# A change to a kernel

A Trainium2 kernel in raw Bass. Each change is traced through the code before it is run; then its result is given, and at the end why.

## The inputs

The reference program's inputs, by name, type and shape:

~~~text
x: float32 [16, 256, 256]
ctx_1024: float32 [16, 120, 256]
L0_attn_norm1_w: float32 [256]
L0_attn_norm2_w: float32 [256]
L0_attn_conv_w: float32 [256, 4]
L0_attn_conv_b: float32 [256]
L0_attn_wq: float32 [256, 256]
L0_attn_wk: float32 [256, 256]
L0_attn_wv: float32 [256, 256]
L0_attn_wb: float32 [256, 16]
L0_attn_wa: float32 [256, 16]
L0_attn_wo: float32 [256, 256]
L0_attn_wg: float32 [256, 691]
L0_attn_wu: float32 [256, 691]
L0_attn_wd: float32 [691, 256]
L0_xattn_Wq: float32 [256, 256]
L0_xattn_bq: float32 [256]
L0_xattn_Wk: float32 [256, 256]
L0_xattn_bk: float32 [256]
L0_xattn_Wv: float32 [256, 256]
L0_xattn_bv: float32 [256]
L0_xattn_Wo: float32 [256, 256]
L0_xattn_bo: float32 [256]
L0_ffn_Wr: float32 [256, 8]
L0_ffn_br: float32 [8]
L0_ffn_W1: float32 [8, 256, 1024]
L0_ffn_b1: float32 [8, 1024]
L0_ffn_W2: float32 [8, 1024, 512]
L0_ffn_b2: float32 [8, 512]
L0_ffn_W3: float32 [8, 512, 256]
L0_ffn_b3: float32 [8, 256]
~~~

## The kernel

This version passes the check below. Parts that the changes do not touch are left out, as marked.

~~~python
import math
from contextlib import ExitStack
from functools import partial
import concourse.bass as bass
from concourse import mybir
F32 = mybir.dt.float32
I32 = mybir.dt.int32
U32 = mybir.dt.uint32
ALU = mybir.AluOpType
ACT = mybir.ActivationFunctionType
AX = mybir.AxisListType.X
P = 128
NB, T, D = 16, 256, 256
G = D // P
J = T // P
JB, TB = J, P
R, Q, V = 8, 4, 4
CHUNKS = TB // R
H, HD = 16, 16
KC = 4
INNER = int(D * 2.7)
IC = -(-INNER // P)
ILAST = INNER - (IC - 1) * P
CTX = 120
NE, F1, F2 = 8, 4 * D, 2 * D
NTOK = NB * T
TILES = NTOK // P
SLOTS = (NTOK + NE * (P - 1)) // P
REGION = NTOK + P
XROW = D + 4
WBUFS = 3
WSIZES = (G * F1, F1 // P * F2, F2 // P * D, F1, F2, D)
WPARTS = tuple(sum(WSIZES[:i]) for i in range(len(WSIZES)))
# ... lines 34 to 40 stand in the diff
        body(*(None if n is None else (n, n % 2, n // 2) for n in items))
    def looped(i, c):
        c += base
        return i * 2 + c, c % 2, i + c // 2
    loops = (count - first - after) // 2
    for step in range(first):
        at(step)
    with eng.Fori(0, loops) as i:
        for u in range(2):
# ... lines 50 to 55 stand in the diff
    names = "abcdef"[:len(dims)]
    return flat.rearrange(f"p ({' '.join(names)}) -> p {' '.join(names)}", **dict(zip(names, dims)))
def column(vec):
    return vec.rearrange("(g p) -> p g", p=P)
def row(vec, parts=P):
    return vec.rearrange("(o n) -> o n", o=1).to_broadcast([parts, vec.shape[0]])
def scan_state(arena, sem):
    s = {n: shaped(arena(math.prod(dims)), dims) for n, dims in (
        ("q", (2, TB, HD)), ("k", (2, TB, HD)),
        ("vo", (2, HD, TB)),
        ("gate", (JB, 2, 2, TB)),
        ("nab", (JB, 2, TB)),
        ("S", (2, R, HD, HD)),
        ("kn", (2, R, HD)),
        ("sk", (2, V, HD, HD + 1)),
        ("w", (2, HD)), ("outer", (2, HD, HD)), ("so", (2, Q, HD, HD)))}
    for n in ("kn_done", "v_done", "sk_done", "w_done", "outer_done", "S_done", "o_out"):
        s[n] = sem("s_" + n)
    for n in ("S_read", "o_fold", "o_done"):
        s[n] = [sem(f"s_{n}{h}") for h in range(2)]
    return s
def next_keys(nc, s, jb, t, u, n):
    nc.vector.tensor_tensor(s["kn"][:, :, u:u + n], s["k"][:, :, bass.ds(t, n)],
                            s["nab"][:, jb, :, bass.ds(t, n)].rearrange("p h (t o) -> p h t o", o=1).to_broadcast([P, 2, n, HD]),
                            ALU.mult).then_inc(s["kn_done"], 1)
def next_values(nc, s, jb, vo, t, u, n):
    nc.vector.tensor_tensor(s["sk"][:, :, u:u + n, :, HD], vo[:, :, :, bass.ds(t, n)].rearrange("p h d t -> p h t d"),
                            s["gate"][:, jb, :, 0, bass.ds(t, n)].rearrange("p h (t o) -> p h t o", o=1).to_broadcast([P, 2, n, HD]),
                            ALU.mult).then_inc(s["v_done"], 1)
def scan_start(nc, s, jb, vo):
    next_keys(nc, s, jb, 0, 0, R)
    next_values(nc, s, jb, vo, 0, 0, V)
def scan_step(nc, dve, s, jb, vo, c, u, last=False):
    g = c + jb * CHUNKS
    t = c * R + u
    n = lambda h: g * (2 * R) + (2 * u + h + 1)
    first = isinstance(c, int) and c == 0
    keys = jb * (2 * CHUNKS - 1) + c * 2
    values = jb * (4 * CHUNKS - 1) + c * 4
    before, now = s["S"][:, :, (u - 1) % R], s["S"][:, :, u]
    for h in range(2):
        dve.wait_ge(s["S_done"], n(h))
        if h == 0 and u % 4 == 0:
            dve.wait_ge(s["kn_done"], keys + (1 if u or first else 0))
        nc.vector.tensor_tensor(s["sk"][:, h, u % V, :, 0:HD], before[:, h], s["kn"][:, h, u:u + 1].to_broadcast([P, HD, HD]),
                                ALU.mult).then_inc(s["sk_done"], 1)
    for h in range(2):
        dve.wait_ge(s["sk_done"], n(h))
        if h == 0 and u % 2 == 0:
            dve.wait_ge(s["v_done"], values + (max(u // 2, 1) if first else u // 2))
        nc.vector.tensor_reduce(s["w"][:, h], s["sk"][:, h, u % V], AX, ALU.add).then_inc(s["w_done"], 1)
    for h in range(2):
        dve.wait_ge(s["w_done"], n(h))
        nc.vector.tensor_tensor(s["outer"][:, h], s["w"][:, h].rearrange("p (v o) -> p v o", o=1).to_broadcast([P, HD, HD]),
                                s["k"][:, h, bass.ds(t, 1)].to_broadcast([P, HD, HD]), ALU.mult).then_inc(s["outer_done"], 1)
    if u % 2 and not (last and u > V):
        next_values(nc, s, jb, vo, t + (V - 1), (u - 1) % V, 2)
    if u % 4 == 3 and not last:
        next_keys(nc, s, jb, t + (R - 3), u - 3, 4)
    for h in range(2):
        dve.wait_ge(s["outer_done"], n(h))
        if u % Q == 0:
            dve.wait_ge(s["S_read"][h], g * (R // Q) + (u // Q + 1))
        nc.vector.scalar_tensor_tensor(now[:, h], before[:, h], s["gate"][:, jb, h, 1, bass.ds(t, 1)], s["outer"][:, h],
                                       ALU.mult, ALU.add).then_inc(s["S_done"], 1)
def scan_chunk(nc, dve, s, jb, vo, c, last=False):
    for u in range(R):
        scan_step(nc, dve, s, jb, vo, c, u, last)
def read_out(nc, pool, s, jb, vo, c, z, h):
    g = c + jb * CHUNKS
    done = g * (R // Q) + z
    now = bass.ds(c * R + z * Q, Q)
    pool.wait_ge(s["S_done"], g * (2 * R) + (2 + 2 * (z * Q + Q - 1) + h + 1))
    pool.wait_ge(s["o_done"][h], done + 1)
    x = s["so"][:, h]
    nc.gpsimd.tensor_tensor(x, s["S"][:, h, z * Q:(z + 1) * Q],
                            s["q"][:, h, now].rearrange("p t (o d) -> p t o d", o=1).to_broadcast([P, Q, HD, HD]),
                            ALU.mult).then_inc(s["S_read"][h], 1)
    pool.wait_ge(s["S_read"][h], done + 3)
    for f, half in enumerate((8, 4, 2)):
        nc.gpsimd.tensor_tensor(x[:, :, :, 0:half], x[:, :, :, 0:half], x[:, :, :, half:2 * half], ALU.add).then_inc(s["o_fold"][h], 1)
        pool.wait_ge(s["o_fold"][h], done * 3 + (f + 1))
    nc.gpsimd.tensor_tensor(vo[:, h, :, now].rearrange("p v t -> p t v"), x[:, :, :, 0], x[:, :, :, 1],
                            ALU.add).then_inc(s["o_done"][h], 1)
def store_o(sp, s, k, jb, vo):
    for h in range(2):
        sp.wait_ge(s["o_done"][h], 1 + (jb + 1) * (TB // Q))
        sp.dma_start(k["o"][jb, h * (NB // 4):(h + 1) * (NB // 4)].rearrange("m g q (h d) t -> (m g q h) d t", d=HD), vo[:, h]).then_inc(s["o_out"], 16)
def front_and_scan(nc, sem, w, k, s, arena):
    ident = k["ident"]
    with ExitStack() as ctx:
        sb = lambda n, shape, d=F32: ctx.enter_context(nc.sbuf_tensor("f_" + n, shape, d))
        ps = lambda n, shape: ctx.enter_context(nc.psum_tensor("f_" + n, shape, F32))
        wqkv = sb("wqkv", [P, 3, G, D])
        wba = sb("wba", [P, G, 48])
        n1 = sb("n1", [P, G])
        cw, cb = sb("cw", [P, G, KC]), sb("cb", [P, G])
        xt = sb("xt", [P, 2, 2, D])
        ss, ms, rstd = (sb(n, [P, 2, 2]) for n in ("ss", "ms", "rstd"))
        xn = sb("xn", [P, 2, 2, D])
# ... lines 156 to 161 stand in the diff
        raw_q, raw_k, vo = (sb(n, [P, 2, HD, TB]) for n in ("raw_q", "raw_k", "vo"))
        values = [vo, s["vo"]]
# ... lines 164 to 170 stand in the diff
        ct, cT = sb("ct", [CTX, 2, D]), sb("cT", [P, 2, G, CTX])
        kE = shaped(arena(2 * G * 2 * CTX), (2, G, 2, CTX))
# ... lines 173 to 183 stand in the diff
            sem("f_" + n) for n in ("ss_done", "ms_done", "rstd_done", "xn_done", "T_done", "tail_done", "xT_done", "conv_done",
                                    "xc_done", "proj_done", "evac_done"))
        raw_in = {n: [sem(f"f_raw_in_{n}{h}") for h in range(2)] for n in "kqv"}
        gate_in = [sem(f"f_gate_in{h}") for h in range(2)]
        gate_done, nab_done, sq_done, fold_done, root_done, rn_done, norm_done = (
            sem("f_" + n) for n in ("gate_done", "nab_done", "sq_done", "fold_done", "root_done", "rn_done",
                                    "norm_done"))
        cT_done, cT_out, k_done, v_done, kE_done, vP_done = (
            sem("f_" + n) for n in ("cT_done", "cT_out", "k_done", "v_done", "kE_done", "vP_done"))
        M = NB // 2
        NSMALL, NW = 4, 5
        SETUPS = 12
        TAPS = KC * G
        block = ctx.enter_context(nc.Block())
        @block.sync
        def _(sp):
            def load_rows(jb):
                def load(a):
                    n, s, m = a
                    if since(n, 2):
                        sp.wait_ge(xn_done, (n - 1) * 2)
                    sp.dma_start(xt[:, s], w["x"].rearrange("(m q) (j p) f -> j m p q f", q=2, p=P)[jb, bass.ds(n - jb * M, 1)]
                                 .rearrange("m p q f -> p (m q) f")).then_inc(x_in[s], 16)
                pipeline(sp, M, 1, load, base=jb * M)
            def load_raw(jb, h):
# ... lines 209 to 211 left out
                for i in range(2):
                    sp.dma_start(s["gate"][:, jb, h, i], half(k["gates"][jb, i]).rearrange("m g q h t -> (m g q h) t")).then_inc(gate_in[h], 16)
                if jb:
                    sp.wait_ge(norm_done, 4 * jb)
                for i, name, dst in ((1, "k", raw_k), (0, "q", raw_q), (2, "v", values[jb])):
                    sp.wait_ge(out[i], 16 * pairs)
                    sp.dma_start(dst[:, h], half(k["qkv"][jb, i]).rearrange("m g q (h d) t -> (m g q h) d t", d=HD)).then_inc(raw_in[name][h], 16)
            load_rows(0)
# ... lines 220 to 225 stand in the diff
                    if since(n, 2):
                        sp.wait_ge(cT_done, n - 1)
                    sp.dma_start(ct[:, slot], w["ctx_1024"][bass.ds(n, 1)].rearrange("o c f -> c (o f)")).then_inc(ct_in[slot], 16)
                if c:
                    n, slot, m = c
                    sp.wait_ge(kE_done, (n + 1) * 2 * G)
                    sp.dma_start(k["kE"][bass.ds(n, 1)].rearrange("o p x -> p (o x)"), kE[:, slot].rearrange("p g a c -> p (g a c)")).then_inc(kv_out[slot], 16)
                    sp.wait_ge(vP_done, (n + 1) * 2)
                    sp.dma_start(k["vP"][bass.ds(n, 1)].rearrange("o p x -> p (o x)"), vP[:, slot].rearrange("c h a d -> c (h a d)")).then_inc(kv_out[slot], 16)
            pipeline(sp, NB, 3, contexts)
# ... lines 236 to 239 left out
            store_o(sp, s, k, 0, values[0])
            sp.wait_ge(s["o_out"], 32)
        @block.gpsimd
        def _(pool):
            nc.gpsimd.memset(wba[:], 0.0).then_inc(set_up, 1)
            nc.gpsimd.memset(ident[:], 0.0).then_inc(zeroed, 1)
            nc.gpsimd.memset(k["exponent"][:], -0.5).then_inc(set_up, 1)
            nc.gpsimd.memset(k["eps"][:, 0], D * RMS_EPS).then_inc(set_up, 1)
            nc.gpsimd.memset(k["eps"][:, 1], LN_EPS).then_inc(set_up, 1)
            nc.gpsimd.memset(xT[:], 0.0).then_inc(set_up, 1)
            nc.gpsimd.memset(alpha_bias[:], GATE_BIAS).then_inc(set_up, 1)
            nc.gpsimd.memset(len_eps[:], RMS_EPS).then_inc(set_up, 1)
            nc.gpsimd.memset(ones[:], 1.0).then_inc(set_up, 1)
            nc.gpsimd.memset(vP[:], 0.0).then_inc(set_up, 1)
            nc.gpsimd.iota(number[:], [[0, 1]], base=0, channel_multiplier=1).then_inc(set_up, 1)
            nc.gpsimd.memset(s["S"][:, :, R - 1], 0.0).then_inc(set_up, 1)
            pool.wait_ge(zeroed, 1)
            nc.gpsimd.affine_select(out=ident[:], in_=ident[:], compare_op=ALU.not_equal, fill=1.0, base=0,
                                    pattern=[[-1, P]], channel_multiplier=1).then_inc(set_up, 1)
            pool.wait_ge(set_up, SETUPS)
            def inverse_rms(a):
                if a:
                    n, slot, m = a
                    pool.wait_ge(ss_done, (n + 1) * 2)
                    nc.gpsimd.tensor_tensor(ms[:, slot], ss[:, slot], k["eps"][:, 0], ALU.add).then_inc(ms_done, 1)
                    pool.wait_ge(ms_done, n + 1)
                    nc.gpsimd.tensor_tensor(rstd[:, slot], ms[:, slot], k["exponent"][:], ALU.pow).then_inc(rstd_done, 1)
            pipeline(pool, M, 1, inverse_rms)
            for h in range(2):
                pool.sem_inc(s["S_read"][h], 2)
                pool.sem_inc(s["o_done"][h], 1)
            pool.wait_ge(norm_done, 4)
# ... lines 272 to 282 left out
            with pool.Fori(M, CHUNKS) as c:
                outputs(c)
        @block.vector
        def _(dve):
            dve.wait_ge(set_up, SETUPS)
            nc.vector.tensor_scalar(bit[:], number[:], HD.bit_length() - 1, 1, ALU.logical_shift_right, ALU.bitwise_and).then_inc(parity_done, 1)
            dve.wait_ge(parity_done, 1)
            nc.vector.tensor_copy(parity[:, 1:2], bit[:]).then_inc(parity_done, 1)
            dve.wait_ge(parity_done, 2)
            nc.vector.tensor_scalar(parity[:, 0:1], parity[:, 1:2], -1.0, 1.0, ALU.mult, ALU.add).then_inc(parity_done, 1)
            dve.wait_ge(small_in, 16 * NSMALL)
            nc.vector.tensor_scalar(n1[:], n1[:], float(D) ** 0.5, None, ALU.mult).then_inc(n1_scaled, 1)
            def step(a, b):
                if a:
                    n, slot, m = a
                    dve.wait_ge(rstd_done, n + 1)
                    if since(n, 2):
                        dve.wait_ge(T_done, n - 1)
                    for q in range(2):
                        nc.vector.tensor_scalar(xn[:, slot, q], xt[:, slot, q], rstd[:, slot, q:q + 1], None, ALU.mult).then_inc(xn_done, 1)
                if b:
                    n, slot, m = b
                    dve.wait_ge(xT_done, (n + 1) * G)
                    if since(n, 1):
                        dve.wait_ge(xc_done, n)
                    for c in range(KC):
                        for g in range(G):
                            src = xT[:, slot, g, :, c:c + TB]
                            if c == 0:
                                ins = nc.vector.tensor_scalar(acc[:, g], src, cw[:, g, 0:1], cb[:, g:g + 1], ALU.mult, ALU.add)
                            else:
                                dve.wait_ge(conv_done, n * TAPS + ((c - 1) * G + g + 1))
                                ins = nc.vector.scalar_tensor_tensor(acc[:, g], src, cw[:, g, c:c + 1], acc[:, g], ALU.mult, ALU.add)
# ... lines 316 to 327 stand in the diff
                        if half < 8:
                            dve.wait_ge(fold_done, folds)
# ... lines 330 to 352 stand in the diff
            dve.wait_ge(nab_done, 2)
# ... lines 354 to 378 stand in the diff
            dve.wait_ge(nab_done, 4)
            dve.wait_ge(norm_done, 8)
            scan_start(nc, s, 1, values[1])
        @block.scalar
        def _(act):
            with nc.allow_non_contiguous_dma(reason="small vectors"):
                act.dma_start(n1[:], column(w["L0_attn_norm1_w"])).then_inc(small_in, 16)
# ... lines 386 to 402 stand in the diff
                    act.wait_ge(x_in[slot], m * 16 + 16)
                    if since(n, 2):
                        act.wait_ge(T_done, n - 1)
                    for q in range(2):
# ... lines 407 to 418 stand in the diff
                    n, slot, m = a
                    act.wait_ge(T_done, n + 1)
                    if since(n, 2):
                        act.wait_ge(conv_done, (n - 1) * TAPS)
                    pair = bass.ds(n - jb * M, 1)
                    if jb:
                        nc.scalar.activation(xT[:, slot, :, :, 0:KC - 1], tail[:, pair].rearrange("p m g q t -> p (m g) q t"), ACT.Copy).then_inc(halo_done, 1)
                    for g in range(G):
                        nc.scalar.activation(xT[:, slot, g, :, KC - 1:], pT[:, g], ACT.Copy, scale=n1[:, g:g + 1]).then_inc(xT_done, 1)
                        if not jb:
                            nc.scalar.activation(tail[:, pair, g].rearrange("p m q t -> p (m q) t"), pT[:, g, :, TB - KC + 1:], ACT.Copy,
                                                 scale=n1[:, g:g + 1]).then_inc(tail_done, 1)
                if c:
                    projected(jb, c, 2)
                    gates(jb, c)
            def projected(jb, c, i):
                n, slot, m = c
# ... lines 436 to 438 left out
                nc.scalar.activation(st[:, i], pp[:, i], ACT.Copy).then_inc(evac_done, 1)
# ... lines 440 to 442 left out
            def gates(jb, c):
                n, slot, m = c
                act.wait_ge(proj_done, n * 4 + 4)
                if since(n, 1):
                    act.wait_ge(out[3], n * 64)
                nc.scalar.activation(bst[:].rearrange("p q t -> p (q t)"), pp[0:48, 3, 0], ACT.Copy).then_inc(evac_done, 1)
                act.wait_ge(evac_done, n * 4 + 4)
                for i in range(2):
                    for g in range(G):
                        act.dma_start(k["gates"][jb, i, bass.ds(n - jb * M, 1), g].rearrange("m q h t -> h (m q) t"),
# ... lines 453 to 472 stand in the diff
                if a:
                    n, slot, m = a
                    act.wait_ge(cT_done, n + 1)
                    if since(n, 2):
                        act.wait_ge(v_done, n - 1)
                    nc.scalar.activation(cT[:, slot], pc[:], ACT.Copy).then_inc(cT_out, 1)
                if b:
                    n, slot, m = b
                    act.wait_ge(k_done, n + 1)
                    if since(n, 2):
                        act.wait_ge(kv_out[slot], m * 32)
                    for g in range(G):
                        for p in range(2):
                            nc.scalar.activation(kE[:, slot, g, p], pk[:, g], ACT.Identity, bias=bkp[:, g, p:p + 1],
                                                 scale=parity[:, p:p + 1]).then_inc(kE_done, 1)
                    act.wait_ge(v_done, n + 1)
                    for p in range(2):
                        nc.scalar.activation(vP[:, slot, :, p, p * HD:(p + 1) * HD],
# ... lines 491 to 503 stand in the diff
                    if since(n, 1):
                        pe.wait_ge(xT_done, n * G)
                        if not jb:
                            pe.wait_ge(tail_done, n * G)
                    for q in range(2):
# ... lines 509 to 521 stand in the diff
                        pe.wait_ge(evac_done, n * 4 + (i - 3))
                    if i < 3:
                        for go in range(G):
                            for g in range(G):
                                ins = nc.tensor.matmul(pp[:, i, go], wqkv[:, i, g, go * P:(go + 1) * P], x(g),
                                                       start=(g == 0), stop=(g == G - 1))
                    else:
                        for g in range(G):
                            ins = nc.tensor.matmul(pp[0:48, i, 0], wba[:, g], x(g), start=(g == 0), stop=(g == G - 1))
                    ins.then_inc(proj_done, 1)
# ... lines 532 to 538 stand in the diff
                    pe.wait_ge(ct_in[slot], m * 16 + 16)
                    if since(n, 1):
                        pe.wait_ge(cT_out, n)
                    for g in range(G):
                        ins = nc.tensor.transpose(pc[:, g], ct[:, slot, g * P:(g + 1) * P], ident[0:CTX, 0:CTX])
                    ins.then_inc(cT_done, 1)
                if b:
                    n, slot, m = b
# ... lines 547 to 549 left out
                    for go in range(G):
                        for g in range(G):
                            ins = nc.tensor.matmul(pk[:, go], wk[:, g, go * P:(go + 1) * P], cT[:, slot, g], start=(g == 0), stop=(g == G - 1))
# ... lines 553 to 555 left out
                    for g in range(G):
                        nc.tensor.matmul(pv[0:CTX], cT[:, slot, g], wv[:, g], start=(g == 0), stop=False)
                    nc.tensor.matmul(pv[0:CTX], ones[:], bv[:], start=False, stop=True).then_inc(v_done, 1)
            pipeline(pe, NB, 2, keys_values)
def scan_and_post(nc, sem, w, k, s, arena):
    ident, before, ones, total = k["ident"], k["before"], k["ones"], k["total"]
    SCALE = HD ** -0.5
    M, STAGES = NB // 2, "abfcde"
# ... lines 564 to 567 left out
    with ExitStack() as ctx:
        sb = lambda n, shape, d=F32: ctx.enter_context(nc.sbuf_tensor("p_" + n, shape, d))
        ps = lambda n, shape: ctx.enter_context(nc.psum_tensor("p_" + n, shape, F32))
        w_mix, wg, wu, wd = sb("w_mix", [P, G, D]), sb("wg", [P, G, INNER]), sb("wu", [P, G, INNER]), sb("wd", [P, IC, D])
# ... lines 572 to 575 left out
        oT, xt, h, hn, r, x1 = (sb(n, [P, 2, D]) for n in ("oT", "xt", "h", "hn", "r", "x1"))
        xh, kept = sb("xh", [P, 2, D]), sb("kept", [P, 2, D])
        hT, x1T, qT, aT, x2T = (sb(n, [P, G, 2 * P]) for n in ("hT", "x1T", "qT", "aT", "x2T"))
        ss, ms, rstd = (sb(n, [P, 2]) for n in ("ss", "ms", "rstd"))
        gate, prod = sb("gate", [P, 2, 2 * P]), sb("prod", [P, IC, 2 * P])
# ... lines 581 to 592 left out
        py = ps("py", [P, 2, D])
# ... lines 594 to 599 left out
        w_in, set_up, scaled, o_in, x_in, k_in, v_in = (
            sem("p_" + n) for n in ("w_in", "set_up", "scaled", "o_in", "x_in", "k_in", "v_in"))
        (mix_done, h_done, ss_done, ms_done, rstd_done, hn_done, T_done, hT_done, xh_done, kept_done) = (
            sem("p_" + n) for n in ("mix_done", "h_done", "ss_done", "ms_done", "rstd_done", "hn_done", "T_done", "hT_done", "xh_done",
                                    "kept_done"))
        (gu_done, gate_done, prod_done, down_done, r_done, st_done, mv_done, ve_done, rs_done, x1_done) = (
            sem("p_" + n) for n in ("gu_done", "gate_done", "prod_done", "down_done", "r_done", "st_done", "mv_done",
                                    "ve_done", "rs_done", "x1_done"))
        (x1T_done, x1T_out, xb_done, q_done, q_out, score_done, max_done, exp_done, rec_done, norm_done) = (
            sem("p_" + n) for n in ("x1T_done", "x1T_out", "xb_done", "q_done", "q_out", "score_done", "max_done", "exp_done",
                                    "rec_done", "norm_done"))
# ... lines 611 to 620 left out
        NW = 6 + 6
# ... lines 622 to 696 left out
        def _(pool):
# ... lines 698 to 739 left out
            def step(jb, step):
                on, a, b, f, c, d, e = at(jb, step)
                parts = [(x, z, h) for x in chunks(jb, step) for z in range(R // Q) for h in range(2)]
                first = 2 if len(parts) > 4 else 0
                def outputs(some):
                    for x, z, h in some:
                        read_out(nc, pool, s, 1, s["vo"], x, z, h)
                outputs(parts[:first])
                if "e" in on:
                    send(e)
                outputs(parts[first:first + 1])
                if "f" in on:
                    inverse_std(f, mv, mv_done, ve, ve_done, rs, rs_done)
                if "c" in on:
                    biased(c)
                outputs(parts[first + 1:first + 2])
                if "d" in on:
                    inverse_std(d, mv2, mv2_done, ve2, ve2_done, rs2, rs2_done)
                if "a" in on:
                    inverse_rms(a)
                    doubled(a)
                outputs(parts[first + 2:])
# ... lines 762 to 771 left out
        def _(dve):
# ... lines 773 to 817 left out
            def normalise(n, q):
                dve.wait_ge(rec_done, n * 2 + (q + 1))
                nc.vector.tensor_tensor(pr[:, q], pr[:, q], rc[:, q].rearrange("p (h o) -> p h o", o=1).to_broadcast([P, H, CTX]),
                                        ALU.mult).then_inc(norm_done, 1)
# ... lines 822 to 938 left out
        def _(act):
# ... lines 940 to 959 left out
            def normalise(n, q):
                act.wait_ge(rec_done, n * 2 + (q + 1))
                for head in range(H):
                    ins = nc.scalar.activation(pr[:, q, head], pr[:, q, head], ACT.Copy, scale=rc[:, q, head:head + 1])
                ins.then_inc(norm_done, 1)
# ... lines 965 to 1039 left out
        def _(pe):
# ... lines 1041 to 1071 left out
            def queries(c):
# ... lines 1073 to 1101 left out
            def values(d):
# ... lines 1103 to 1111 left out
            def count(e):
# ... lines 1113 to 1202 left out
def load_expert(sp, w, k, e):
    wt, w_in = k["wt"], k["w_in"]
# ... lines 1205 to 1212 left out
    for i, (dst, src, c) in enumerate(pieces):
# ... lines 1214 to 1216 left out
def dispatch(nc, sem, w, k):
# ... lines 1218 to 1220 left out
    with ExitStack() as ctx:
        sb = lambda n, s, d=F32: ctx.enter_context(nc.sbuf_tensor("d_" + n, s, d))
        sums = ctx.enter_context(nc.psum_tensor("d_sums", [P, NE], F32))
# ... lines 1224 to 1234 left out
        def close(eng, some):
            eng.wait_ge(ends, 2)
            for e in some:
                after = eng.value_load(row_end[0:1, e:e + 1], min_val=0, max_val=NE * REGION - P)
# ... lines 1239 to 1250 left out
        def _(dve):
# ... lines 1252 to 1263 left out
            while d < NE:
                dve.wait_ge(tables, m)
                src, dst = upto[(m - 3) % 2], upto[(m - 2) % 2]
# ... lines 1267 to 1296 left out
def experts(nc, sem, w, k, out):
    ident, wt, w_in = k["ident"], k["wt"], k["w_in"]
    C1, C2, HALF = F1 // P, F2 // P, F1 // 2
    W1_AT, W2_AT, W3_AT, B1_AT, B2_AT, B3_AT = WPARTS
    with ExitStack() as ctx:
        sb = lambda n, s, d=F32: ctx.enter_context(nc.sbuf_tensor("e_" + n, s, d))
        ps = lambda n, s: ctx.enter_context(nc.psum_tensor("e_" + n, s, F32))
        xt = sb("xt", [P, 2, XROW])
        token = sb("token", [P, 2, 1], U32)
        xb = sb("xb", [P, 2, D])
        xT = sb("xT", [P, G, P])
# ... lines 1308 to 1321 left out
        py = ps("py", [P, D])
# ... lines 1323 to 1343 left out
            def step(a, b):
                if a:
                    n, s, m = a
                    at = weights(pool, n)
                    pool.wait_ge(w_in, loads(pool, n))
                    pool.wait_ge(x_in[s], m * 16 + 16)
                    if since(n, 2):
                        pool.wait_ge(r_done, n)
                    pool.sem_inc(k["carry"], 1)
                    nc.gpsimd.tensor_tensor(xb[:, s], xt[:, s, 0:D], wt[:, bass.ds(at + B3_AT, D)], ALU.add).then_inc(xb_done, 1)
                if b:
                    n, s, m = b
                    pool.wait_ge(mv_done, n + 1)
                    nc.gpsimd.tensor_tensor(ve[:], mv[:, 1:2], k["eps"][:, 1, 0:1], ALU.add).then_inc(ve_done, 1)
                    pool.wait_ge(ve_done, n + 1)
                    nc.gpsimd.tensor_tensor(rs[:], ve[:], k["exponent"][:, 0:1], ALU.pow).then_inc(rs_done, 1)
                    pool.wait_ge(row_done, n + 1)
                    pool.sem_inc(k["carry"], 1)
                    pool.indirect_dma_start(out.rearrange("b t f -> (b t) f"), bass.IndirectOffsetOnAxis(ap=token[:, s], axis=0),
                                            y[:, s], None, bounds_check=NTOK - 1, oob_is_err=False).then_inc(row_out[s], 16)
# ... lines 1364 to 1415 left out
            def step(a, b):
                if b:
                    n, s, m = b
                    act.wait_ge(T2_done, n + 1)
                    if since(n, 1):
                        act.wait_ge(y_done, n)
                    nc.scalar.activation(g2[:], pT2[:], ACT.Gelu).then_inc(g2_done, 1)
                if a:
                    n, s, m = a
                    for q in range(2):
                        act.wait_ge(T1_done, n * 2 + q + 1)
                        if since(n, 1):
                            act.wait_ge(h2_done, n)
                        nc.scalar.activation(g1[:, q], pT1[:, q], ACT.Gelu).then_inc(g1_done, 1)
                    if not (isinstance(n, int) and n >= SLOTS - 2):
                        act.wait_ge(xT_done, n + 1)
                        act.wait_ge(xb_done, n + 1)
                        act.wait_ge(token_kept, n + 1)
                        load(n + 2, s)
# ... lines 1435 to 1502 left out
def build(nc, w, out):
    k = {
        "qkv": nc.dram_tensor("qkv", (JB, 3, NB // 2, G, 2, P, TB), F32, kind="Internal").ap(),
        "gates": nc.dram_tensor("gates", (JB, 2, NB // 2, G, 2, H // G, TB), F32, kind="Internal").ap(),
        "o": nc.dram_tensor("o", (JB, NB // 2, G, 2, P, TB), F32, kind="Internal").ap(),
        "kE": nc.dram_tensor("kE", (NB, P, G * 2 * CTX), F32, kind="Internal").ap(),
        "vP": nc.dram_tensor("vP", (NB, CTX, H * 2 * HD), F32, kind="Internal").ap(),
        "routed": nc.dram_tensor("routed", (NE * REGION + P, XROW), F32, kind="Internal").ap(),
    }
    with ExitStack() as ctx:
        sb = lambda n, s, d=F32: ctx.enter_context(nc.sbuf_tensor(n, s, d))
        sem = lambda n: ctx.enter_context(nc.semaphore(n))
        k["ident"] = sb("ident", [P, P])
# ... lines 1516 to 1518 left out
        k["before"] = sb("before", [P, P])
# ... lines 1520 to 1522 left out
        k["w_in"], k["empty_out"] = sem("w_in"), sem("empty_out")
# ... lines 1524 to 1554 left out
~~~

## The check

Each version is built for the chip and then run in the instruction-level simulator with its race detector on. The run must end, and the outputs must be finite and agree with the reference within bounds. A version can fail by a data race, a semaphore race, a deadlock, NaN or inf, wrong values, a read of memory that it has not written, or a refusal by the build. The simulator fills memory that was never written with NaN and refuses most reads of bytes that still belong to an earlier tile. The race detector takes semaphore waits and drains, with what follows from them, as order. Queue order serves between TensorE's matmuls and transposes, except in the row-tile case below; on another engine it does not order a compute instruction's write after an earlier compute instruction's read, whatever the distance. It also counts as data races, when nothing orders them, two engines on one PSUM bank and 32-partition quadrant, reads included; two matmuls from different row tiles of one tiling mode into one bank and quadrant; and two Pool instructions in which different Q7 cores both read or both write the same 16 partitions, the cores being counted from each operand's start partition. A wait on an engine's compute instruction covers its earlier compute instructions. Most reads of SBUF or PSUM bytes last written under another tensor's name are refused, padding included.

## Change 1, to the kernel above

~~~diff
--- before.py
+++ after.py
@@ -34,7 +34,7 @@
 WROW = sum(WSIZES)
 WDMAS = len(WSIZES) + 1
 RMS_EPS, LN_EPS, GATE_BIAS = 1e-6, 1e-5, 4.0
-def pipeline(eng, count, depth, body, base=0, after=0):
+def pipeline(eng, count, depth, body, base=0, after=0, between={}):
     first = depth - 1 + (0 if base >= 2 else 2)
     def at(step):
         items = [base + step - d if 0 <= step - d < count else None for d in range(depth)]
@@ -50,6 +50,7 @@
             body(*(looped(i, first + u - d) for d in range(depth)))
     for step in range(first + 2 * loops, count + depth - 1):
         at(step)
+        between.get(step, lambda: None)()
 def since(n, k):
     return not isinstance(n, int) or n >= k
 def shaped(flat, dims):
@@ -156,6 +157,8 @@
         xT = sb("xT", [P, 2, G, 2, TB + KC - 1])
         tail = sb("tail", [P, NB // 2, G, 2, KC - 1])
         acc = sb("acc", [P, G, 2, TB])
+        wkv = sb("wkv", [P, 4 * D])
+        taps = wkv[:].rearrange("p (c g f) -> p c g f", c=KC, g=G)
         xc = sb("xc", [P, 2, G, 2, TB])
         st = sb("st", [P, 3, G, 2 * TB])
         bst = sb("bst", [48, 2, TB])
@@ -164,7 +167,7 @@
         squares = shaped(arena(HD * TB), (HD, TB))
         lens, roots, rn = shaped(arena(4 * TB), (2, 2, TB)), sb("roots", [P, 2, 2, TB]), sb("rn", [P, 2, 2, TB])
         alpha_bias, len_eps = sb("alpha_bias", [P, 1]), sb("len_eps", [P, 1])
-        wk, wv = sb("wk", [P, G, D]), sb("wv", [P, G, D])
+        wk, wv = (wkv[:, i * G * D:(i + 1) * G * D].rearrange("p (g n) -> p g n", g=G) for i in range(2))
         bk, bkp = sb("bk", [P, G]), sb("bkp", [P, G, 2])
         bv, ones = sb("bv", [1, D]), sb("ones", [1, CTX])
         number, bit, parity = sb("number", [P, 1], I32), sb("bit", [P, 1], I32), sb("parity", [P, 2])
@@ -173,11 +176,12 @@
         vP = sb("vP", [CTX, 2, H // 2, 2, 2 * HD])
         pT = ps("pT", [P, G, 2, TB])
         pp = ps("pp", [P, 4, G, 2 * TB])
+        pa = ps("pa", [P, G, 2 * TB])
         pc = ps("pc", [P, G, CTX])
-        pk = ps("pk", [P, G, CTX])
+        pk = pa[:, :, 0:CTX]
         pv = ps("pv", [P, D])
-        small_in, w_in, zeroed, set_up, n1_scaled, kv_in, parity_done, bkp_done, halo_done = (
-            sem("f_" + n) for n in ("small_in", "w_in", "zeroed", "set_up", "n1_scaled", "kv_in", "parity_done", "bkp_done", "halo_done"))
+        small_in, w_in, zeroed, set_up, n1_scaled, kv_in, taps_done, parity_done, bkp_done, halo_done = (
+            sem("f_" + n) for n in ("small_in", "w_in", "zeroed", "set_up", "n1_scaled", "kv_in", "taps_done", "parity_done", "bkp_done", "halo_done"))
         x_in, ct_in, kv_out = ([sem(f"f_{n}{i}") for i in range(2)] for n in ("x_in", "ct_in", "kv_out"))
         out = [sem(f"f_out_{n}") for n in "qkvg"]
         (ss_done, ms_done, rstd_done, xn_done, T_done, tail_done, xT_done, conv_done, xc_done, proj_done, evac_done) = (
@@ -220,6 +224,9 @@
             for h in range(2):
                 load_raw(0, h)
             load_rows(1)
+            sp.wait_ge(conv_done, 2 * M * TAPS)
+            for t, name in ((wk, "Wk"), (wv, "Wv")):
+                sp.dma_start(t, w["L0_xattn_" + name].rearrange("(g p) n -> p g n", p=P)).then_inc(kv_in, 16)
             def contexts(a, b, c):
                 if a:
                     n, slot, m = a
@@ -316,12 +323,13 @@
                             ins.then_inc(conv_done, 1)
             def lengths(jb, h):
                 p = jb * 2 + h
-                dve.wait_ge(gate_done, 2 * (p + 1))
-                beta, alpha = (s["gate"][:, jb, h, i] for i in range(2))
-                nc.vector.scalar_tensor_tensor(s["nab"][:, jb, h], beta, -1.0, alpha, ALU.mult, ALU.mult).then_inc(nab_done, 1)
-                if jb:
-                    dve.wait_ge(norm_done, 4)
-                for i in range(2):
+                def gates():
+                    dve.wait_ge(gate_done, 2 * (p + 1))
+                    beta, alpha = (s["gate"][:, jb, h, i] for i in range(2))
+                    nc.vector.scalar_tensor_tensor(s["nab"][:, jb, h], beta, -1.0, alpha, ALU.mult, ALU.mult).then_inc(nab_done, 1)
+                    if jb:
+                        dve.wait_ge(norm_done, 4)
+                def sums(i):
                     folds = (p * 2 + i) * 4
                     dve.wait_ge(sq_done, p * 2 + i + 1)
                     for half in (8, 4, 2, 1):
@@ -330,23 +338,32 @@
                         dst = squares[:, 0:half] if half > 1 else lens[:, h, i:i + 1]
                         nc.vector.tensor_tensor(dst, squares[:, 0:half], squares[:, half:2 * half], ALU.add).then_inc(fold_done, 1)
                         folds += 1
-                dve.wait_ge(root_done, p + 1)
-                nc.vector.reciprocal(rn[:, h], roots[:, h]).then_inc(rn_done, 1)
+                def inverse():
+                    dve.wait_ge(root_done, p + 1)
+                    nc.vector.reciprocal(rn[:, h], roots[:, h]).then_inc(rn_done, 1)
+                return gates, partial(sums, 0), partial(sums, 1), inverse
             def normalise(jb, h, i):
                 dst, src, name = ((s["k"], raw_k, "k"), (s["q"], raw_q, "q"))[i]
                 dve.wait_ge(raw_in[name][h], 16 * (jb + 1))
                 dve.wait_ge(rn_done, jb * 2 + h + 1)
                 nc.vector.tensor_tensor(dst[:, h], src[:, h].rearrange("p d t -> p t d"),
                                         rn[:, h, i].rearrange("p (t o) -> p t o", o=1).to_broadcast([P, TB, HD]), ALU.mult).then_inc(norm_done, 1)
-            pipeline(dve, M, 2, step)
-            dve.wait_ge(kv_in, 64)
+            gates, keys, queries, inverse = lengths(0, 0)
+            def first_set():
+                gates()
+                keys()
+            pipeline(dve, M, 2, step, between={M - 1: first_set, M: queries})
+            dve.wait_ge(small_in, 16 * (NSMALL + 2))
             dve.wait_ge(parity_done, 3)
             for g in range(G):
                 nc.vector.tensor_scalar(bkp[:, g], parity[:], bk[:, g:g + 1], None, ALU.mult).then_inc(bkp_done, 1)
-            for h in range(2):
-                lengths(0, h)
-                for i in range(2):
-                    normalise(0, h, i)
+            inverse()
+            for i in range(2):
+                normalise(0, 0, i)
+            for part in lengths(0, 1):
+                part()
+            for i in range(2):
+                normalise(0, 1, i)
             dve.sem_inc(s["S_done"], 2)
             for h in range(2):
                 dve.wait_ge(raw_in["v"][h], 16)
@@ -354,25 +371,19 @@
             dve.wait_ge(norm_done, 4)
             scan_start(nc, s, 0, values[0])
             scan_chunk(nc, dve, s, 0, values[0], 0)
-            step((M, 0, M // 2), None)
-            scan_chunk(nc, dve, s, 0, values[0], 1)
-            step((M + 1, 1, M // 2), (M, 0, M // 2))
-            with dve.Fori(0, M // 2 - 1) as i:
-                for u in range(2):
-                    scan_chunk(nc, dve, s, 0, values[0], i * 2 + (2 + u))
-                    step((i * 2 + (M + 2 + u), u, i + (M // 2 + 1)), (i * 2 + (M + 1 + u), 1 - u, i + (M // 2 + u)))
-            scan_chunk(nc, dve, s, 0, values[0], M)
-            step(None, (2 * M - 1, 1, M - 1))
-            with dve.Fori(M + 1, CHUNKS - 2) as c:
+            with dve.Fori(1, CHUNKS - 2) as c:
                 scan_chunk(nc, dve, s, 0, values[0], c)
             for h in range(2):
-                lengths(1, h)
-                scan_chunk(nc, dve, s, 0, values[0], CHUNKS - 2 + h, last=h == 1)
+                parts = list(lengths(1, h))
+                for u in range(R):
+                    scan_step(nc, dve, s, 0, values[0], CHUNKS - 2 + h, u, last=h == 1)
+                    if u % 2:
+                        parts.pop(0)()
             dve.wait_ge(s["S_done"], 2 + 2 * TB)
             for h in range(2):
                 normalise(1, h, 0)
             for h in range(2):
-                dve.wait_ge(s["o_done"][h], 1 + TB // Q)
+                dve.wait_ge(s["S_read"][h], 2 + TB // Q)
                 normalise(1, h, 1)
             for h in range(2):
                 dve.wait_ge(raw_in["v"][h], 32)
@@ -386,17 +397,19 @@
                 act.dma_start(cb[:], column(w["L0_attn_conv_b"])).then_inc(small_in, 16)
                 for g in range(G):
                     act.dma_start(cw[:, g], w["L0_attn_conv_w"][g * P:(g + 1) * P, :]).then_inc(small_in, 16)
+                act.wait_ge(small_in, 16 * NSMALL)
                 for i, name in enumerate(("L0_attn_wq", "L0_attn_wk", "L0_attn_wv")):
                     act.dma_start(wqkv[:, i], w[name].rearrange("(g p) n -> p g n", p=P)).then_inc(w_in, 16)
                 act.wait_ge(set_up, 1)
                 act.dma_start(wba[:, :, 0:H], w["L0_attn_wb"].rearrange("(g p) n -> p g n", p=P)).then_inc(w_in, 16)
                 act.dma_start(wba[:, :, 32:32 + H], w["L0_attn_wa"].rearrange("(g p) n -> p g n", p=P)).then_inc(w_in, 16)
-                for t, name in ((wk, "Wk"), (wv, "Wv")):
-                    act.dma_start(t[:], w["L0_xattn_" + name].rearrange("(g p) n -> p g n", p=P)).then_inc(kv_in, 16)
-                act.dma_start(bk[:], column(w["L0_xattn_bk"])).then_inc(kv_in, 16)
-                act.dma_start(bv[:], row(w["L0_xattn_bv"], 1)).then_inc(kv_in, 16)
+                act.dma_start(bk[:], column(w["L0_xattn_bk"])).then_inc(small_in, 16)
+                act.dma_start(bv[:], row(w["L0_xattn_bv"], 1)).then_inc(small_in, 16)
             act.wait_ge(n1_scaled, 1)
             act.wait_ge(set_up, SETUPS)
+            for c in range(KC):
+                for g in range(G):
+                    nc.scalar.activation(taps[:, c, g], ident[:], ACT.Copy, scale=cw[:, g, c:c + 1]).then_inc(taps_done, 1)
             def step(jb, a, b, c):
                 if a:
                     n, slot, m = a
@@ -407,12 +420,21 @@
                         nc.scalar.activation(xn[:, slot, q], xt[:, slot, q], ACT.Square, accum_out=ss[:, slot, q:q + 1]).then_inc(ss_done, 1)
                 if c:
                     projected(jb, c, 0)
+                if a and jb:
+                    n, slot, m = a
+                    act.wait_ge(rstd_done, n + 1)
+                    for q in range(2):
+                        nc.scalar.activation(xn[:, slot, q], xt[:, slot, q], ACT.Copy, scale=rstd[:, slot, q:q + 1]).then_inc(xn_done, 1)
                 if b:
                     n, slot, m = b
                     act.wait_ge(conv_done, (n + 1) * TAPS)
                     if since(n, 2):
                         act.wait_ge(proj_done, (n - 1) * 4)
-                    nc.scalar.activation(xc[:, slot], acc[:], ACT.Silu).then_inc(xc_done, 1)
+                    if jb:
+                        for g in range(G):
+                            nc.scalar.activation(xc[:, slot, g].rearrange("p q t -> p (q t)"), pa[:, g], ACT.Silu, bias=cb[:, g:g + 1]).then_inc(xc_done, 1)
+                    else:
+                        nc.scalar.activation(xc[:, slot], acc[:], ACT.Silu).then_inc(xc_done, 1)
                 if c:
                     projected(jb, c, 1)
                 if a:
@@ -453,20 +475,29 @@
                                       bst[32 * i + g * H // G:32 * i + (g + 1) * H // G]).then_inc(out[3], 16)
             def lengths(jb, h):
                 p = jb * 2 + h
-                act.wait_ge(gate_in[h], 32 * (jb + 1))
-                beta, alpha = (s["gate"][:, jb, h, i] for i in range(2))
-                nc.scalar.activation(beta, beta, ACT.Sigmoid).then_inc(gate_done, 1)
-                nc.scalar.activation(alpha, alpha, ACT.Sigmoid, bias=alpha_bias[:, 0:1]).then_inc(gate_done, 1)
-                for i, (name, src) in enumerate((("k", raw_k), ("q", raw_q))):
+                def gates():
+                    act.wait_ge(gate_in[h], 32 * (jb + 1))
+                    beta, alpha = (s["gate"][:, jb, h, i] for i in range(2))
+                    nc.scalar.activation(beta, beta, ACT.Sigmoid).then_inc(gate_done, 1)
+                    nc.scalar.activation(alpha, alpha, ACT.Sigmoid, bias=alpha_bias[:, 0:1]).then_inc(gate_done, 1)
+                def square(i):
+                    name, src = (("k", raw_k), ("q", raw_q))[i]
                     act.wait_ge(raw_in[name][h], 16 * (jb + 1))
                     if p or i:
                         act.wait_ge(fold_done, (p * 2 + i) * 4)
                     nc.scalar.activation(squares[:], src[:, h], ACT.Square).then_inc(sq_done, 1)
-                act.wait_ge(fold_done, (p + 1) * 8)
-                nc.scalar.activation(roots[:, h], lens[:, h], ACT.Sqrt, bias=len_eps[:, 0:1]).then_inc(root_done, 1)
-            pipeline(act, M, 3, partial(step, 0))
-            for h in range(2):
-                lengths(0, h)
+                def root():
+                    act.wait_ge(fold_done, (p + 1) * 8)
+                    nc.scalar.activation(roots[:, h], lens[:, h], ACT.Sqrt, bias=len_eps[:, 0:1]).then_inc(root_done, 1)
+                return gates, partial(square, 0), partial(square, 1), root
+            gate_0, keys, queries, root = lengths(0, 0)
+            def first_set():
+                gate_0()
+                keys()
+            pipeline(act, M, 3, partial(step, 0), after=1, between={M - 1: first_set, M: queries})
+            root()
+            for part in lengths(0, 1):
+                part()
             pipeline(act, M, 3, partial(step, 1), base=M)
             act.wait_ge(bkp_done, G)
             def keys_values(a, b):
@@ -491,13 +522,14 @@
                                              pv[0:CTX].rearrange("c (h p d) -> c h p d", p=2, d=HD)[:, :, p], ACT.Copy).then_inc(vP_done, 1)
             pipeline(act, NB, 2, keys_values)
             for h in range(2):
-                lengths(1, h)
+                for part in lengths(1, h):
+                    part()
         @block.tensor
         def _(pe):
             pe.wait_ge(set_up, SETUPS)
-            def step(jb, a, b, c):
-                if c:
-                    projections(c, (0, 1))
+            def step(jb, a, b, c_):
+                if c_:
+                    projections(c_, (0, 1), jb)
                 if a:
                     n, slot, m = a
                     pe.wait_ge(xn_done, (n + 1) * 2)
@@ -509,13 +541,26 @@
                         for g in range(G):
                             ins = nc.tensor.transpose(pT[:, g, q], xn[:, slot, q, g * P:(g + 1) * P], ident[:])
                     ins.then_inc(T_done, 1)
-                if c:
-                    projections(c, (2, 3))
-            def projections(c, which):
-                n, slot, m = c
+                if b and jb:
+                    n, slot, m = b
+                    pe.wait_ge(xT_done, (n + 1) * G)
+                    if isinstance(n, int) and n == M:
+                        pe.wait_ge(taps_done, TAPS)
+                    if isinstance(n, int) and n == M:
+                        pe.wait_ge(conv_done, M * TAPS)
+                    else:
+                        pe.wait_ge(xc_done, M + (n - M) * G)
+                    for g in range(G):
+                        for c in range(KC):
+                            nc.tensor.matmul(pa[:, g], taps[:, c, g], xT[:, slot, g, :, c:c + TB], start=(c == 0),
+                                             stop=(c == KC - 1)).then_inc(conv_done, 1)
+                if c_:
+                    projections(c_, (2, 3), jb)
+            def projections(x, which, jb):
+                n, slot, m = x
                 if isinstance(n, int) and n == 0:
                     pe.wait_ge(w_in, 16 * NW)
-                pe.wait_ge(xc_done, n + 1)
+                pe.wait_ge(xc_done, M + (n - M + 1) * G if jb else n + 1)
                 x = lambda g: xc[:, slot, g].rearrange("p q t -> p (q t)")
                 for i in which:
                     if since(n, 1):
@@ -532,7 +577,9 @@
             pipeline(pe, M, 3, partial(step, 0))
             pe.wait_ge(tail_done, M * G)
             pipeline(pe, M, 3, partial(step, 1), base=M)
-            pe.wait_ge(kv_in, 64)
+            pe.wait_ge(kv_in, 32)
+            pe.wait_ge(small_in, 16 * (NSMALL + 2))
+            pe.wait_ge(xc_done, M + M * G)
             def keys_values(a, b):
                 if a:
                     n, slot, m = a
~~~

### Trace

1. Hunks in order.
- `pipeline` gains `between`, run after the tail steps.
- `wkv` [P,1024] replaces `wk`, `wv` and also holds `taps`.
- PSUM gains `pa`; `pk` becomes a view of it. Semaphore `taps_done` is new.
- SP loads Wk and Wv after `conv_done` reaches 2\*M\*TAPS.
- DVE `lengths` is split into parts. The h=0 parts except `inverse` move into the pipeline tail, all second-half front steps leave DVE, and one wait becomes `S_read`.
- ACT adds a wait on `small_in`, counts bk and bv on it, builds taps, and in jb=1 writes `xn` and reads `pa`.
- PE does the jb=1 convolution, with new `xc_done` counts.

2. Space. `wkv` is 4096 bytes, and the old pair was 2 × 2048, so SBUF does not grow. For PSUM, pT takes 2048 bytes (one bank), pp 8192 (four) and pa 2048 (one). pc and pv, at a bank each, bring the total to eight. Before, it was pT, pp, pc, pk, pv with one bank spare. One `pa[:, g]` is 1 KiB, so no matmul crosses a bank.

3. Pipeline trips. DVE jb=0 has depth 2: first=3, loops=(8-3)//2=2, loop steps 3 to 6, tail 7 and 8. Keys 7 and 8 both run. ACT has depth 3 and `after=1`: first=4, loops=3//2=1, loop steps 4 and 5, tail 6 to 9. Both keys run. With base=M, first=2, so b=M occurs at integer step 1 and `n == M` is met there. Loop steps are 2 to 7, tail 8 and 9.

4. Can the moved first set deadlock? After ACT step 7, projections through n=5 have been issued. `load_raw(0,0)` loads a half of four pairs, n=0 to 3; the formula for `pairs` is left out. SP's `load_rows(0)` last waits `xn_done` 12, which DVE meets at n=5. ACT then does the sigmoids and `square(0)`, and DVE folds to 4. ACT step 8 needs conv 7, which DVE issues after those folds, and its `xT` was written in ACT step 7. `square(1)` waits `fold_done` 4, DVE folds to 8, and `root` waits 8. For p=1, squares wait 8 and 12, and the root waits 16. Everything advances.

5. Shared scratch. `squares` is refilled only after the fold count. `lens` uses index h. In jb=1, DVE writes `lens` after a `sq_done` that follows the earlier root on ACT. `roots` is rewritten after `fold_done` 24, which follows the older reciprocals. `rn` is protected by `dve.wait_ge(norm_done, 4)`. These orders are complete.

6. `small_in`. DVE's wait for 64 could have been met by the bk and bv loads. The new `act.wait_ge(small_in, 16 * NSMALL)` precedes their issue, so only n1, cb and two cw loads meet it. Both users of bk and bv wait 96. `kv_in` now totals 32, which is PE's new wait.

7. Taps. KC\*G\*128=1024 elements fill `wkv` exactly. ACT reads `cw` after its own 64 wait and `ident` after `set_up` 12 (eleven memsets or iota plus the select). Each tap is diag(cw), so the product with it scales channel rows correctly. PE waits `taps_done` 8 at n=M. SP overwrites after `conv_done` 128, so the last tap read is finished. All names are `wkv`, so a read finds bytes written under its own tensor's name.

8. `conv_done` has two incrementers. DVE gives 8 per n, 64 in all. PE waits 64 before its first matmul and then gives KC\*G=8 per n. DVE's waits are all below 64. ACT waits 72 for n=8 and 128 for n=15. There is no mixing.

9. `xn_done` also has two. DVE reaches 16. ACT waited `T_done` 8 at a=7, and PE had waited `xn_done` 16 before those transposes, so ACT's later increments are ordered. ACT's Square then Copy both write `xn`; `rstd_done` runs through Pool's `ss_done` wait and orders them. Square waits `T_done` n-1, protecting the earlier transpose input. SP reloads `xt` at `(n - 1) * 2`, which now follows the Copy that reads it.

10. `rstd` has no wait against its new ACT reader by name. Pool writes n after `ss_done` (n+1)\*2, and ACT's Copy of n-2 is earlier on ACT than those squares; a wait on an engine's compute instruction covers its earlier compute instructions. Pool's second-half calls lie in the left-out lines 272 to 282, untouched by the diff.

11. `pa`. Group g=0 ends before g=1 opens with `start`. The Trainium skill's page "PSUM — Partial Sum Buffer" says a first matmul clears bits, not data, over the bank, so g=0's finished sums survive. n=9 waits `xc_done` 8+2=10, both ACT reads of n=8; n=15 waits 22. The final wait 8+16=24 precedes `pk`. ACT waits all eight matmuls before reading. No bank conflict is left.

12. Matmul operands. `xT[:, slot, g, :, c:c+TB]` is [P,2,128] with a pitch of 131, against an output of [P,256]. Both have 256 elements, within 512, and element alignment holds. Whether the builder insists on equal ranks is not printed, and the Trainium skill does not say. The pattern itself has only element steps along the partition.

13. `xT` timing. PE waits `(n + 1) * G`; the halo copy is an earlier ACT instruction. ACT rewrites a slot after `conv_done` (n-1)\*8. Projections wait 8+(n-7)\*2: 10 for n=8, correct. The bias `cb` replaces the first tap's addition, so the values agree apart from rounding.

14. jb=1 cycle check. PE projections of c use the previous step's `xc`; ACT projection 0 then allows `xn`; PE transposes and convolves b from the previous step's `xT`; ACT then does `xc`. Pool's rstd needs scan chunks, and DVE no longer waits directly for the front before chunk 14. SP's 128 wait follows `load_rows(1)` and both `load_raw(0, h)`, so it holds back nothing that the convolutions need.

15. Scan tail. Chunks 1 to 13 loop, then 14 and 15, with four parts at u=1,3,5,7. All four are consumed. ACT reaches `lengths(1,0)` independently of chunks 14 and 15. `k` is replaced after the final `S_done`. For `q`, S_read is 2+32=34, i.e. the last multiply that reads q; later folds touch only `so` and `vo`, which DVE does not write here.

16. Names: `gate_0` avoids hiding ACT's `gates`, and `c_` keeps PE's item apart from the tap index. One semaphore is added.

17. No fault was found. The riskiest access is PE overwriting `pa` behind ACT's Silu, closed by `pe.wait_ge(xc_done, M + (n - M) * G)`. The main residual doubt is the unequal rank in the new matmul. The forecast is that the version passes.

Verdict before the run: it passes the check (chance of passing: 80 in 100).

### Result

The version passed the check.

## Why change 1 passed

A near version deadlocked:

~~~text
DeadlockException: Deadlock detected!
simulate(): machine quiescent with 10 timeline(s) still parked — deadlock:
  Core 0: ACT waits for PE, PE waits for ACT.
  The program has branches, so an instruction said to be still to come may never run.
  Core 0: ACT is stuck at I-2370 (EventSemaphore, just before kernel.py:437): f_conv_done (Sem143) is 56 and must be >= 64. PE I-3056 (Matmult, kernel.py:555) would add 1, but comes 27 instructions after I-3021, where PE is stuck; 39 more instructions would add to it.
[cut]
~~~

From that version to this one:

~~~diff
--- before.py
+++ after.py
@@ -495,5 +495,5 @@
                 gate_0()
                 keys()
-            pipeline(act, M, 3, partial(step, 0), between={M - 1: first_set, M: queries})
+            pipeline(act, M, 3, partial(step, 0), after=1, between={M - 1: first_set, M: queries})
             root()
             for part in lengths(0, 1):
~~~

The easiest place to break is the handshake moved into the tail. `between.get(step, lambda: None)()` stands only in the tail loop, so a key reached inside the `Fori` is silently skipped; this rule comes from the code.

DVE, with depth 2, has first=3 and loops=(8-3)//2=2. Its tail is steps 7 and 8, so `first_set` runs after step 7 and waits `gate_done` 2.

On ACT, depth 3 gives first=4. With `after=1`, loops=(8-4-1)//2=1, the tail is 6 to 9, and key `M - 1`=7 runs. That supplies the two sigmoids and the first square.

In the near version loops=(8-4)//2=2, the tail is 8 and 9, and key 7 never runs. DVE then has conv for n=0 to 6, which is 7 × 8 = 56, and likely parks at `dve.wait_ge(gate_done, 2 * (p + 1))`. ACT in step 8 needs `(n + 1) * TAPS`=64 for n=7. That is the message: `f_conv_done` "is 56 and must be >= 64". The missing eight increments are DVE's. The message names a later PE matmul because PE also increments this semaphore; the visible part does not name DVE.

The rest holds by `pe.wait_ge(conv_done, M * TAPS)`, the `xc_done` counts before `pa` is rewritten, and SP's wait for all taps to be read.

On a chip. No chip run of this version is shown, and a pass in the simulator leaves that open.

The trace in hindsight. The forecast was right. Step 3 decided it: it computed ACT's tail as 6 to 9 and found that both keys run; step 4 then showed that the parts advance. It did not say what happens without `after=1`.

Step 2 is false in "with one bank spare": at its own measure of a bank each, the old pT 1, pp 4, pc 1, pk 1 and pv 1 already make eight, so `pa` takes over the bank of `pk` and none was spare. The other printed counts recompute.

Step 4 rests on `pairs`, whose definition is left out, and step 10 on Pool's left-out second-half calls. The pass settles, for build and simulator, the rank doubt of step 12 and the PSUM fit.

To carry over. When work is hooked to a step of a partly rolled loop, compute for each engine, from its own depth and tail reserve, whether that step is outside the rolled part, and pair each skipped or run hook with the waits of the other engines.
